# Hand-synchronised kernel for a quantised 3×3 convolution block followed by a spectral convolution block, both with group norm and residual

A Trainium2 kernel in raw Bass, reviewed for correctness before it was run.

## The reference

~~~python
import numpy as np
import jax
import jax.numpy as jnp
def _softmax(x, axis=-1):
    return jax.nn.softmax(x, axis=axis)
def _gelu(x):
    return jax.nn.gelu(x, approximate=True)
def _silu(x):
    return jax.nn.silu(x)
def _sigmoid(x):
    return jax.nn.sigmoid(x)
def _layernorm(x, axis=-1, eps=1e-5):
    m = jnp.mean(x, axis=axis, keepdims=True)
    v = jnp.var(x, axis=axis, keepdims=True)
    return (x - m) / jnp.sqrt(v + eps)
def _scatter_add(tgt, idx, src, axis=0):
    return tgt.at[idx].add(src)
def _segment_sum(src, seg, n):
    return jax.ops.segment_sum(src, seg, n)
kernel_name = 'mk_conv_preact_d2_conv_nchw32_e1a23c'
def setup_inputs(seed: int = 0):
    np.random.seed(seed)
    _w = jnp.asarray
    def _rec_inputs():
        import jax
        import jax.numpy as jnp
        _gk = jax.random.key(seed)
        x = -7.109e-05 + 0.9999 * jax.random.normal(jax.random.fold_in(_gk, 1), (8, 32, 512, 512), jnp.float32)
        return x
    x = _rec_inputs()
    def _L0_conv_setup():
        import jax, jax.numpy as jnp
        import numpy as np
        from jax import lax
        MAXV = 127.0
        def _quantize_per_tensor(t):
            s = jnp.max(jnp.abs(t))
            q = jnp.clip(jnp.round(t * (MAXV / s)), -MAXV, MAXV)
            return (q, s)
        key = jax.random.key(seed)
        k1, k2, k3 = jax.random.split(key, 3)
        x = jax.random.normal(k1, (8, 32, 512, 512), dtype=jnp.float32)
        weight = jax.random.normal(k2, (32, 32, 3, 3), dtype=jnp.float32) * 0.06
        bias = jax.random.normal(k3, (32,), dtype=jnp.float32) * 0.05
        return {'x': x, 'weight': weight, 'bias': bias}
    _L0_conv_all = _L0_conv_setup()
    _L0_conv_in = {k: v for k, v in _L0_conv_all.items() if k in ('weight', 'bias', )}
    del _L0_conv_all
    def _L1_conv_setup():
        import jax, jax.numpy as jnp
        import numpy as np
        B, DV, NX, NY = (8, 32, 256, 256)
        KX, KY = (16, 16)
        key = jax.random.key(seed)
        k1, k2, k3 = jax.random.split(key, 3)
        x = jax.random.normal(k1, (B, DV, NX, NY), dtype=jnp.float32)
        R_real = jax.random.uniform(k2, (DV, DV, 2 * KX, KY), dtype=jnp.float32)
        R_imag = jax.random.uniform(k3, (DV, DV, 2 * KX, KY), dtype=jnp.float32)
        return {'x': x, 'R_real': R_real, 'R_imag': R_imag}
    _L1_conv_all = _L1_conv_setup()
    _L1_conv_in = {k: v for k, v in _L1_conv_all.items() if k in ('R_real', 'R_imag', )}
    del _L1_conv_all
    return {
        "x": x,
        "L0_conv_weight": _L0_conv_in["weight"],
        "L0_conv_bias": _L0_conv_in["bias"],
        "L1_conv_R_real": _L1_conv_in["R_real"],
        "L1_conv_R_imag": _L1_conv_in["R_imag"],
    }
def reference(x, L0_conv_weight, L0_conv_bias, L1_conv_R_real, L1_conv_R_imag):
    import jax
    import jax.numpy as jnp
    def _L0_conv_ref(x, weight, bias):
        import jax, jax.numpy as jnp
        import numpy as np
        from jax import lax
        MAXV = 127.0
        def _quantize_per_tensor(t):
            s = jnp.max(jnp.abs(t))
            q = jnp.clip(jnp.round(t * (MAXV / s)), -MAXV, MAXV)
            return (q, s)
        qx, sx = _quantize_per_tensor(x)
        qw, sw = _quantize_per_tensor(weight)
        out = lax.conv_general_dilated(qx, qw, window_strides=(1, 1), padding=((1, 1), (1, 1)), dimension_numbers=('NCHW', 'OIHW', 'NCHW'))
        out = out * (sx * sw / (MAXV * MAXV))
        return out + bias.reshape(1, -1, 1, 1)
    def _L1_conv_ref(x, R_real, R_imag):
        import jax, jax.numpy as jnp
        import numpy as np
        B, DV, NX, NY = (8, 32, 256, 256)
        KX, KY = (16, 16)
        nX, nY = (x.shape[-2], x.shape[-1])
        kX = R_real.shape[2] // 2
        kY = R_real.shape[3]
        xf = jnp.fft.rfft2(x, norm='ortho')
        ix = jnp.concatenate([jnp.arange(kX), nX - kX + jnp.arange(kX)])
        xc = xf[:, :, ix, :kY]
        R = jax.lax.complex(R_real, R_imag)
        y = jnp.einsum('ijab,ejab->eiab', R, xc)
        out_f = jnp.zeros_like(xf).at[:, :, ix, :kY].set(y)
        return jnp.fft.irfft2(out_f, s=(nX, nY), norm='ortho')
    def _gn(v, G=16, eps=1e-5):
        B_, C_, H_, W_ = v.shape
        g = v.reshape(B_, G, C_ // G, H_, W_)
        m = jnp.mean(g, axis=(2, 3, 4), keepdims=True)
        s = jnp.var(g, axis=(2, 3, 4), keepdims=True)
        return ((g - m) / jnp.sqrt(s + eps)).reshape(v.shape)
    def _ln_c(v, eps=1e-6):
        m = jnp.mean(v, axis=1, keepdims=True)
        s = jnp.var(v, axis=1, keepdims=True)
        return (v - m) / jnp.sqrt(s + eps)
    def _ln_t(v, eps=1e-5):
        m = jnp.mean(v, axis=-1, keepdims=True)
        s = jnp.var(v, axis=-1, keepdims=True)
        return (v - m) / jnp.sqrt(s + eps)
    def _to_tokens(v):
        B_, C_, H_, W_ = v.shape
        return v.reshape(B_, C_, H_ * W_).transpose(0, 2, 1)
    def _from_tokens(t, like):
        B_, C_, H_, W_ = like.shape
        return t.transpose(0, 2, 1).reshape(B_, C_, H_, W_)
    x = x + _L0_conv_ref(_gn(x), L0_conv_weight, L0_conv_bias)
    x = x + _L1_conv_ref(_gn(x), L1_conv_R_real, L1_conv_R_imag)
    return x
_drawn_inputs = setup_inputs
def setup_inputs(seed=0):
    import zlib
    import numpy as np
    out = dict(_drawn_inputs(seed))
    spreads = {}
    factors = {}
    for name, (base, spread) in spreads.items():
        noise = np.random.default_rng([zlib.crc32(name.encode()), seed]).standard_normal(out[name].shape)
        drawn = base * np.exp(spread * noise) if base else spread * noise
        out[name] = jnp.asarray(drawn.astype(out[name].dtype))
    for name, factor in factors.items():
        out[name] = (out[name] * factor).astype(out[name].dtype)
    return out
~~~

## The kernel

A first version; none has passed the check yet.

The kernel runs both residual blocks on one core with explicit semaphores. Group statistics come first. The convolution then runs as exact bf16 integer matmuls over four-row groups packed on 128 partitions, and x1 is stored to DRAM. The spectral block is a truncated DFT written as matmuls along h and w, with the second group norm folded into the spectra, a per-mode complex channel mix, and a two-matmul inverse added to x1. One ring, one reused `area` and eight PSUM banks carry all phases.

~~~python
import numpy as np
import concourse.bass as bass
from concourse import mybir
from contextlib import ExitStack
F32 = mybir.dt.float32
BF16 = mybir.dt.bfloat16
ALU = mybir.AluOpType
ACT = mybir.ActivationFunctionType
AXX = mybir.AxisListType.X
ds = bass.ds
C = 32
HW = 512
GC = 2
NG = C // GC
KM = 16
NJ = 4
MAGIC = 12582912.0
QMAX = 127.0
EPS = 1e-5
WP = HW + 4
NS = KM + 1
NK = 2 * NS
def build(nc, x, wt, bias, rt, eh, ew, gj, ei, ident, mean, gsel, bsel, pair, edge, out):
    B = x.shape[0]
    NB = min(4, B)
    HB = B // NB
    NT = B * NG
    GT = B * C
    CT = NB * C
    FT = GC * HW * HW // 128
    NCH = HW // 16
    T = B * NCH
    SL = 8
    NBODY = T // SL
    BPB = NCH // SL
    SH = BPB.bit_length() - 1
    FC = NJ * HW
    x1 = nc.dram_tensor("x1_scratch", [B, C, HW, HW], F32, kind="Internal").ap()
    x_groups = x.rearrange("b (g c) (p h) w -> (b g) (c p) (h w)", c=GC, p=64)
    x_rows = x.rearrange("b c (n g r) w -> b n r c g w", g=4, r=4)
    x1_rows = x1.rearrange("b c (n g r) w -> b n r c g w", g=4, r=4)
    x1_chan = x1.rearrange("b c (p j) w -> (b c) p (j w)", j=NJ)
    out_chan = out.rearrange("b c (p j) w -> (b c) p (j w)", j=NJ)
    ctx = ExitStack()
    with ctx:
        def sb(name, shape, dt=F32):
            return ctx.enter_context(nc.sbuf_tensor(name, shape, dt))
        def sem(name):
            return ctx.enter_context(nc.semaphore(name))
        ring = sb("ring", [128, SL * FC])
        area = sb("area", [128, max(NJ * NK * CT, 7 * FT // 2)])
        x2 = sb("x2", [128, KM * KM * 2 * B])
        spec = sb("spec", [128, 2 * 2 * KM * KM])
        dtab = sb("dtab", [128, NK * 2 * KM])
        yz = sb("yz", [64, 4 * HW])
        ymix = sb("ymix", [C, 2 * 2 * 2 * B * 2 * KM])
        eh_s = sb("eh_s", [128, NJ * NK])
        ew_s = sb("ew_s", [128, 4 * 2 * KM])
        gj_s = sb("gj_s", [64, NJ * 128])
        ei_s = sb("ei_s", [2 * KM, HW])
        id_s = sb("id_s", [128, 128])
        mean_s = sb("mean_s", [128, 128])
        gsel_s = sb("gsel_s", [NT, 128])
        bsel_s = sb("bsel_s", [NT, B])
        pair_s = sb("pair_s", [128, 128])
        edge_s = sb("edge_s", [128, 2 * NBODY])
        ones_s = sb("ones_s", [1, 128])
        stat = sb("stat", [128, 4 * NT])
        bnst = sb("bnst", [128, 2 * NJ * 6])
        mv = sb("mv", [128, (GT + 1) * 2])
        mv1 = sb("mv1", [128, 4])
        wst = sb("wst", [128, 3 * 128 + 3 * 128])
        wq = sb("wq", [128, 3 * 128], BF16)
        wqb = sb("wqb", [64, 3 * 128], BF16)
        bcol = sb("bcol", [128, 1])
        dev = sb("dev", [128, 256])
        sc = sb("sc", [128, 40])
        qtab = sb("qtab", [128, 2 * B])
        rhs_t = sb("rhs_t", [NT, 2 * B])
        ps = [ctx.enter_context(nc.psum_tensor(f"ps{k}", [128, 2048], F32)) for k in range(2)]
        def bank(k, p=128):
            return ps[k // 4][0:p, (k % 4) * 512:(k % 4 + 1) * 512]
        junk_v = area[:, 0:FT // 2]
        junk_a = area[:, FT // 2:FT // 2 + FT]
        sqs = area[:, 3 * FT // 2:7 * FT // 2].rearrange("p (s f) -> p s f", s=2)
        qn = 16 * WP // 2
        q = area[:, 0:qn].bitcast(BF16).rearrange("p (g w) -> p g w", g=16)
        qb = area[0:64, qn:2 * qn].bitcast(BF16).rearrange("p (g w) -> p g w", g=16)
        u = area[:, 2 * qn:2 * qn + 2 * FC].rearrange("p (s f) -> p s f", s=2)
        yt = area[:, 0:NJ * NK * CT].rearrange("p (v k c) -> p v k c", v=4, k=NK)
        tmix = area[0:2 * KM, 0:GT * 64]
        r_s = ring[:, 4 * FC:8 * FC].rearrange("p (m i) -> p m i", i=C)
        def xslot(k):
            return ring[:, k * FC:(k + 1) * FC]
        def gslot(k):
            return ring[:, k * FT:(k + 1) * FT]
        x2v = x2[:].rearrange("p (m c) -> p m c", c=2 * B)
        def specv(ri, half, b4):
            n = KM * KM
            return spec[32 * b4:32 * b4 + 32, (2 * ri + half) * n:(2 * ri + half + 1) * n]
        def mixv(n, kk, ri):
            return bank(2 * (n % 2) + kk, C)[:, 0:32 * B].rearrange("p (y r b) -> p r b y", y=KM, r=2)[:, ri]
        ymix_v = ymix[:].rearrange("p (s k o b r y) -> p s k o b r y", s=2, k=2, o=2, b=B, r=2)
        def ymixv(n, kk, o, ri):
            return ymix_v[:, n % 2, kk, o, :, ri]
        def turnv(n, kk, o):
            return bank(4 + 2 * (n % 2) + kk, 2 * KM)[:, o * B * C:(o + 1) * B * C]
        def tmixv(n, kk, o):
            v = tmix.rearrange("p (t o x) -> p t o x", o=2, x=2 * KM)
            return v[:, :, o, 2 * n + kk]
        s_const = sem("constants_landed")
        s_rl = sem("r_landed")
        s_g_in = [sem(f"group_landed{k}") for k in range(4)]
        s_asum = sem("act_sum_done")
        s_dsum = sem("dve_sum_done")
        s_mean = sem("group_mean_done")
        s_nmean = sem("negmean_copied")
        s_sq = sem("squares_done")
        s_max = sem("largest_square_done")
        s_ones = sem("ones_done")
        s_dch = sem("dve_chain")
        s_f1p = sem("f1_pe")
        s_f1d = sem("f1_dve")
        s_f1a = sem("f1_act")
        s_wst0 = sem("weights_cleared")
        s_wl = sem("weights_landed")
        s_x_in = [sem(f"chunk_landed{k}") for k in range(SL)]
        s_x_out = [sem(f"chunk_stored{k}") for k in range(SL)]
        s_u = sem("scaled_done")
        s_r = sem("rounded_done")
        s_q = sem("quantised_done")
        s_xb = sem("bias_added")
        s_conv = sem("conv_done")
        s_ev = sem("x1_done")
        s_c_in = [sem(f"channel_landed{k}") for k in range(4)]
        s_bn = sem("bn_stats_done")
        s_ag = sem("bn_aggr_done")
        s_mv = sem("x1_stats_kept")
        s_h = sem("h_transform_done")
        s_he = sem("h_transform_copied")
        s_tr = sem("transposed")
        s_te = sem("transposed_copied")
        s_w2 = sem("w_transform_done")
        s_we = sem("w_transform_copied")
        s_mvt = sem("x1_stats_transposed")
        s_cm = sem("channel_means_ready")
        s_gm = sem("group_means_done")
        s_cv = sem("channel_variances_ready")
        s_gv = sem("group_variances_done")
        s_ve = sem("x1_variances_ready")
        s_rt = sem("x1_roots_ready")
        s_sp = sem("spectra_done")
        s_xv = sem("x2_from_vector")
        s_xa = sem("x2_from_scalar")
        s_mx = sem("mixed")
        s_mev = sem("mixed_copied_vector")
        s_mea = sem("mixed_copied_scalar")
        s_mt = sem("mixed_transposed")
        s_mtv = sem("mixed_transposed_copied_vector")
        s_mta = sem("mixed_transposed_copied_scalar")
        s_e_in = [sem(f"x1_landed{k}") for k in range(SL)]
        s_e_out = [sem(f"out_stored{k}") for k in range(SL)]
        s_tz = sem("z_weights_done")
        s_z = sem("z_done")
        s_ze = sem("z_copied")
        s_o = sem("inverse_done")
        s_add = sem("out_done")
        NCONST = 10
        block = ctx.enter_context(nc.Block())
        @block.sync
        def _(sp):
            for dst, src in ((eh_s[:], eh), (ew_s[:], ew), (gj_s[:], gj), (ei_s[:], ei), (id_s[:], ident), (mean_s[:], mean),
                             (gsel_s[:], gsel), (bsel_s[:], bsel), (pair_s[:], pair), (edge_s[:], edge)):
                sp.dma_start(dst, src).then_inc(s_const, 16)
            for k in range(4):
                sp.dma_start(gslot(k), x_groups[k]).then_inc(s_g_in[k], 16)
            with sp.Fori(1, NT // 4) as i:
                for k in range(4):
                    sp.wait_ge(s_sq, i * 4 + (k - 3))
                    sp.dma_start(gslot(k), x_groups[ds(i * 4 + k, 1)].rearrange("o p f -> (o p) f")).then_inc(
                        s_g_in[k], 16)
            def load(k, b, m):
                for r in range(4):
                    sp.dma_start(xslot(k)[32 * r:32 * r + 32, :].rearrange("p (g w) -> p g w", g=4),
                                 x_rows[ds(b, 1), ds(m * SL + k, 1), r].rearrange("o q c g w -> (o q c) g w")
                                 ).then_inc(s_x_in[k], 16)
            sp.wait_ge(s_sq, NT)
            for k in range(SL):
                load(k, 0, 0)
            with sp.Fori(1, NBODY) as i:
                for k in range(SL):
                    sp.wait_ge(s_x_out[k], i * 64)
                    load(k, (i >> SH).with_bounds(min_val=0, max_val=B - 1), (i & (BPB - 1)).with_bounds(min_val=0, max_val=BPB - 1))
            for k in range(SL):
                sp.wait_ge(s_x_out[k], NBODY * 64)
            for k in range(4):
                sp.dma_start(xslot(k), x1_chan[k]).then_inc(s_c_in[k], 16)
            sp.dma_start(ring[:, 4 * FC:8 * FC], rt).then_inc(s_rl, 16)
            with sp.Fori(1, GT // 4) as i:
                for k in range(4):
                    sp.wait_ge(s_bn, i * 4 + (k - 3))
                    sp.wait_ge(s_h, i * 4 + (k - 3))
                    sp.dma_start(xslot(k), x1_chan[ds(i * 4 + k, 1)].rearrange("o p f -> (o p) f")).then_inc(
                        s_c_in[k], 16)
            sp.wait_ge(s_bn, GT)
            sp.wait_ge(s_h, GT)
            for k in range(SL):
                if k == 4:
                    sp.wait_ge(s_mx, KM)
                sp.dma_start(xslot(k), x1_chan[k]).then_inc(s_e_in[k], 16)
            with sp.Fori(1, GT // SL) as i:
                for k in range(SL):
                    sp.wait_ge(s_e_out[k], i * 16)
                    sp.dma_start(xslot(k), x1_chan[ds(i * SL + k, 1)].rearrange("o p f -> (o p) f")).then_inc(
                        s_e_in[k], 16)
            for k in range(SL):
                sp.wait_ge(s_e_out[k], (GT // SL) * 16)
        @block.gpsimd
        def _(pool):
            nc.gpsimd.memset(wst[:], 0.0).then_inc(s_wst0, 1)
            pool.wait_ge(s_wst0, 1)
            wm = wst[:, 0:384].rearrange("p (v m) -> p v m", v=3)
            wb = wst[0:64, 384:768].rearrange("p (v m) -> p v m", v=3)
            for r in range(4):
                for ro in range(max(0, r - 1), min(4, r + 2)):
                    pool.dma_start(wm[32 * r:32 * r + 32, :, 32 * ro:32 * ro + 32],
                                   wt[:, r - ro + 1]).then_inc(s_wl, 16)
                pool.dma_start(bcol[32 * r:32 * r + 32, :], bias).then_inc(s_wl, 16)
            pool.dma_start(wb[0:32, :, 96:128], wt[:, 2]).then_inc(s_wl, 16)
            pool.dma_start(wb[32:64, :, 0:32], wt[:, 0]).then_inc(s_wl, 16)
        NWL = (10 + 4 + 2) * 16
        def col(k, p=128):
            return sc[0:p, k:k + 1]
        def st(n, c):
            return stat[:, ds(c + n * NT, 1)] if not isinstance(c, int) else stat[:, n * NT + c:n * NT + c + 1]
        @block.scalar
        def _(act):
            def group_sum(k, landed, n):
                act.wait_ge(s_g_in[k], landed)
                act.activation(junk_a, gslot(k), ACT.Identity, accum_out=st(0, n)).then_inc(s_asum, 1)
            def squares(k, n, free):
                act.wait_ge(s_mean, n + 1)
                act.activation(st(1, n), bank(k)[:, 0:1], ACT.Copy).then_inc(s_nmean, 1)
                act.wait_ge(s_nmean, n + 1)
                if free:
                    act.wait_ge(s_max, n - 1)
                act.activation(sqs[:, k % 2], gslot(k), ACT.Square, bias=st(1, n),
                               accum_out=st(2, n)).then_inc(s_sq, 1)
            for k in range(4):
                if k % 2 == 0:
                    group_sum(k, 16, k)
                if k:
                    squares(k - 1, k - 1, k - 1 >= 2)
            with act.Fori(1, NT // 4) as i:
                for k in range(4):
                    if k % 2 == 0:
                        group_sum(k, i * 16 + 16, i * 4 + k)
                    squares((k - 1) % 4, i * 4 + (k - 1), True)
            squares(3, NT - 1, True)
            act.wait_ge(s_f1d, 1)
            act.activation(sc[0:NT, 7:9], sc[0:NT, 5:7], ACT.Sqrt).then_inc(s_f1a, 1)
            def bias_add(k, done):
                act.wait_ge(s_u, done + 1)
                act.activation(xslot(k), xslot(k), ACT.Identity, bias=bcol[:, 0:1]).then_inc(s_xb, 1)
            def store(k, done, b, m):
                act.wait_ge(s_ev, done + 1)
                for r in range(4):
                    act.dma_start(x1_rows[ds(b, 1), ds(m * SL + k, 1), r].rearrange("o q c g w -> (o q c) g w"),
                                  xslot(k)[32 * r:32 * r + 32, :].rearrange("p (g w) -> p g w", g=4)
                                  ).then_inc(s_x_out[k], 16)
            act.wait_ge(s_wl, NWL)
            for k in range(SL):
                bias_add(k, k)
                if k >= 2:
                    store(k - 2, k - 2, 0, 0)
            with act.Fori(1, NBODY) as i:
                b, m = (i >> SH).with_bounds(min_val=0, max_val=B - 1), (i & (BPB - 1)).with_bounds(min_val=0, max_val=BPB - 1)
                h = i - 1
                bp, mp = (h >> SH).with_bounds(min_val=0, max_val=B - 1), (h & (BPB - 1)).with_bounds(min_val=0, max_val=BPB - 1)
                for k in range(SL):
                    bias_add(k, i * SL + k)
                    if k >= 2:
                        store(k - 2, i * SL + (k - 2), b, m)
                    else:
                        store(k + 6, i * SL + (k - 2), bp, mp)
            for k in (6, 7):
                store(k, T - SL + k, B - 1, BPB - 1)
            for hb in range(HB):
                n0 = hb * CT
                with act.Fori(0, CT // 4) as i:
                    for k in range(4):
                        act.wait_ge(s_h, i * 4 + (n0 + k + 1))
                        act.activation(yz[0:NK, k * HW:(k + 1) * HW], bank(k % 2, NK),
                                       ACT.Copy).then_inc(s_he, 1)
                act.wait_ge(s_ve, hb + 1)
                act.activation(col(7, CT), col(5, CT), ACT.Sqrt).then_inc(s_rt, 1)
                act.wait_ge(s_sp, hb + 1)
                for b4 in range(NB):
                    b = hb * NB + b4
                    for half in range(2):
                        p0 = 64 * half + 32
                        act.activation(x2v[p0:p0 + 32, :, b], specv(1, half, b4), ACT.Copy, scale=-1.0)
                        last = act.activation(x2v[p0:p0 + 32, :, B + b], specv(0, half, b4), ACT.Copy)
                last.then_inc(s_xa, 1)
            def mixed_copy(n):
                act.wait_ge(s_mx, n + 1)
                if n >= 2:
                    act.wait_ge(s_mt, n - 1)
                act.activation(ymixv(n, 1, 0, 0), mixv(n, 1, 0), ACT.Copy)
                act.activation(ymixv(n, 1, 0, 1), mixv(n, 1, 1), ACT.Copy)
                act.activation(ymixv(n, 1, 1, 0), mixv(n, 1, 1), ACT.Copy)
                act.activation(ymixv(n, 1, 1, 1), mixv(n, 1, 0), ACT.Copy, scale=-1.0).then_inc(s_mea, 1)
            def turned_copy(n):
                act.wait_ge(s_mt, n + 1)
                act.activation(tmixv(n, 1, 0), turnv(n, 1, 0), ACT.Copy)
                act.activation(tmixv(n, 1, 1), turnv(n, 1, 1), ACT.Copy).then_inc(s_mta, 1)
            for n in range(KM):
                mixed_copy(n)
                if n:
                    turned_copy(n - 1)
            turned_copy(KM - 1)
            def z_weights(k, t):
                act.activation(yz[0:2 * KM, 2 * HW + 64 * (k % 2):2 * HW + 64 * (k % 2) + 64],
                               tmix[:, ds(t * 64, 64)], ACT.Copy).then_inc(s_tz, 1)
            def z_copy(k, t):
                act.wait_ge(s_z, t + 1)
                act.activation(yz[0:64, (k % 2) * HW:(k % 2 + 1) * HW], bank(4 + k % 2, 64),
                               ACT.Copy).then_inc(s_ze, 1)
            def e_store(k, t):
                act.wait_ge(s_add, t * 2 + 2)
                act.dma_start(out_chan[ds(t, 1)].rearrange("o p f -> (o p) f"), xslot(k)).then_inc(s_e_out[k], 16)
            act.wait_ge(s_mta, KM)
            act.wait_ge(s_mtv, KM)
            z_weights(0, 0)
            z_weights(1, 1)
            for k in range(SL):
                z_copy(k, k)
                if k >= 2:
                    e_store(k - 2, k - 2)
                z_weights(k, k + 2)
            with act.Fori(1, GT // SL - 1) as i:
                for k in range(SL):
                    z_copy(k, i * SL + k)
                    e_store((k - 2) % SL, i * SL + (k - 2))
                    z_weights(k, i * SL + (k + 2))
            for k in range(SL):
                t = GT - SL + k
                z_copy(k, t)
                e_store((k - 2) % SL, t - 2)
                if t + 2 < GT:
                    z_weights(k, t + 2)
            e_store(6, GT - 2)
            e_store(7, GT - 1)
        @block.vector
        def _(dve):
            chain = [0]
            def link(ins):
                chain[0] += 1
                ins.then_inc(s_dch, 1)
                dve.wait_ge(s_dch, chain[0])
            link(nc.vector.memset(ones_s[:], 1.0))
            def group_sum(k, landed, n):
                dve.wait_ge(s_g_in[k], landed)
                nc.vector.scalar_tensor_tensor(out=junk_v, in0=gslot(k)[:, 0:FT // 2], scalar=0.0,
                                               in1=gslot(k)[:, FT // 2:FT], op0=ALU.add, op1=ALU.add,
                                               accum_out=st(0, n)).then_inc(s_dsum, 1)
            def largest(k, n):
                dve.wait_ge(s_sq, n + 1)
                nc.vector.tensor_reduce(st(3, n), sqs[:, k % 2], AXX, ALU.max).then_inc(s_max, 1)
            for k in range(4):
                if k % 2:
                    group_sum(k, 16, k)
                if k:
                    largest(k - 1, k - 1)
            with dve.Fori(1, NT // 4) as i:
                for k in range(4):
                    if k % 2:
                        group_sum(k, i * 16 + 16, i * 4 + k)
                    largest((k - 1) % 4, i * 4 + (k - 1))
            largest(3, NT - 1)
            def newton(n, w):
                v, r, t, y = (sc[0:n, c:c + w] for c in (5, 7, 9, 11))
                link(nc.vector.reciprocal(t, r))
                link(nc.vector.tensor_tensor(y, v, t, ALU.mult))
                link(nc.vector.tensor_tensor(y, y, r, ALU.add))
                link(nc.vector.tensor_scalar(y, y, 0.5, None, ALU.mult))
                link(nc.vector.reciprocal(col(13, n), col(11, n)))
            dve.wait_ge(s_f1p, 1)
            nm, sq, mxs = (bank(0, NT)[:, 128 * n:128 * n + 128] for n in range(3))
            link(nc.vector.tensor_copy(col(1, NT), nm[:, 0:1]))
            link(nc.vector.tensor_reduce(col(2, NT), sq, AXX, ALU.add))
            link(nc.vector.tensor_scalar(col(5, NT), col(2, NT), 1.0 / (128 * FT), EPS, ALU.mult, ALU.add))
            link(nc.vector.tensor_reduce(col(3, NT), mxs, AXX, ALU.max))
            nc.vector.tensor_scalar(col(6, NT), col(3, NT), 1.0e-34, None, ALU.max).then_inc(s_f1d, 1)
            dve.wait_ge(s_f1a, 1)
            newton(NT, 2)
            nc.vector.tensor_tensor(col(15, NT), col(12, NT), col(13, NT), ALU.mult).then_inc(s_f1d, 1)
            dve.wait_ge(s_wl, NWL)
            nc.vector.tensor_reduce(col(16), wst[:], AXX, ALU.max, apply_absolute_value=True).then_inc(s_f1d, 1)
            dve.wait_ge(s_f1p, 2)
            link(nc.vector.tensor_reduce(col(17, 1), bank(1, 1)[:, 0:NT], AXX, ALU.max))
            link(nc.vector.tensor_reduce(col(18, 1), bank(1, 1)[:, 128:256], AXX, ALU.max))
            link(nc.vector.reciprocal(sc[0:1, 20:22], sc[0:1, 17:19]))
            link(nc.vector.tensor_scalar(sc[0:1, 20:22], sc[0:1, 20:22], QMAX, None, ALU.mult))
            link(nc.vector.tensor_tensor(col(22, 1), col(17, 1), col(18, 1), ALU.mult))
            nc.vector.tensor_scalar(col(22, 1), col(22, 1), 1.0 / (QMAX * QMAX), None, ALU.mult).then_inc(s_f1d, 1)
            dve.wait_ge(s_f1p, 3)
            link(nc.vector.tensor_copy(sc[:, 24:27], bank(2)[:, 0:3]))
            link(nc.vector.tensor_tensor(col(27, NT), col(13, NT), col(24, NT), ALU.mult))
            nc.vector.tensor_scalar(rhs_t[:, 0:B], bsel_s[:], col(1, NT), None, ALU.mult)
            nc.vector.tensor_scalar(rhs_t[:, B:2 * B], bsel_s[:], col(27, NT), None, ALU.mult).then_inc(s_f1d, 1)
            link(nc.vector.tensor_scalar(wst[:], wst[:], col(25), None, ALU.mult))
            nc.vector.tensor_scalar(wq[:], wst[:, 0:384], MAGIC, MAGIC, ALU.add, ALU.subtract)
            link(nc.vector.tensor_scalar(wqb[:], wst[0:64, 384:768], MAGIC, MAGIC, ALU.add, ALU.subtract))
            dve.wait_ge(s_f1p, 4)
            link(nc.vector.tensor_copy(qtab[:], bank(3)[:, 0:2 * B]))
            dve.wait_ge(s_sq, NT)
            link(nc.vector.memset(q[:], 0.0))
            link(nc.vector.memset(qb[:], 0.0))
            def quantise(k, done, first_in, b, i):
                if first_in is not None:
                    dve.wait_ge(s_x_in[k], first_in)
                us = u[:, k % 2]
                mcol = qtab[:, ds(b, 1)]
                acol = qtab[:, ds(b + B, 1)]
                nc.vector.tensor_scalar(us, xslot(k), mcol, acol, ALU.add, ALU.mult).then_inc(s_u, 1)
                dve.wait_ge(s_u, done + 1)
                g0 = 4 * (k % 4)
                nc.vector.tensor_scalar(q[:, g0:g0 + 4, 2:2 + HW], us.rearrange("p (g w) -> p g w", g=4), MAGIC, MAGIC,
                                        ALU.add, ALU.subtract).then_inc(s_r, 1)
                dve.wait_ge(s_r, done + 1)
                if k == 0:
                    nc.vector.tensor_scalar(qb[0:32, 15, :], q[0:32, 0, :], edge_s[0:32, ds(i, 1)], None, ALU.mult)
                elif k == 4:
                    nc.vector.tensor_copy(qb[0:32, 15, :], q[0:32, 0, :])
                if k % 4 == 0:
                    nc.vector.tensor_copy(qb[0:32, 0:3, :], q[0:32, 1:4, :])
                else:
                    nc.vector.tensor_copy(qb[0:32, g0 - 1:g0 + 3, :], q[0:32, g0:g0 + 4, :])
                if k == 7:
                    nc.vector.tensor_scalar(qb[32:64, 0, :], q[96:128, 15, :], edge_s[96:128, ds(i + NBODY, 1)], None,
                                            ALU.mult)
                elif k == 3:
                    nc.vector.tensor_copy(qb[32:64, 0, :], q[96:128, 15, :])
                if k % 4 == 3:
                    nc.vector.tensor_copy(qb[32:64, 13:16, :], q[96:128, 12:15, :]).then_inc(s_q, 1)
                else:
                    nc.vector.tensor_copy(qb[32:64, g0 + 1:g0 + 5, :], q[96:128, g0:g0 + 4, :]).then_inc(s_q, 1)
            def combine(k, done):
                dve.wait_ge(s_conv, done + 1)
                dve.wait_ge(s_xb, done + 1)
                nc.vector.scalar_tensor_tensor(out=xslot(k), in0=ps[k % 2][:], scalar=col(26), in1=xslot(k),
                                               op0=ALU.mult, op1=ALU.add).then_inc(s_ev, 1)
            for k in range(SL):
                quantise(k, k, 64, 0, 0)
                if k >= 2:
                    combine(k - 2, k - 2)
            with dve.Fori(1, NBODY) as i:
                b = (i >> SH).with_bounds(min_val=0, max_val=B - 1)
                for k in range(SL):
                    quantise(k, i * SL + k, i * 64 + 64, b, i)
                    combine((k - 2) % SL, i * SL + (k - 2))
            nc.vector.memset(qb[0:32, 15, :], 0.0).then_inc(s_q, 1)
            combine(6, T - 2)
            combine(7, T - 1)
            def statistics(k, landed, n):
                dve.wait_ge(s_c_in[k], landed)
                o = (k % 2) * NJ * 6
                for j in range(NJ):
                    ins = nc.vector.bn_stats(bnst[:, o + 6 * j:o + 6 * j + 6], xslot(k)[:, j * HW:(j + 1) * HW])
                ins.then_inc(s_bn, 1)
                dve.wait_ge(s_bn, n + 1)
                if not isinstance(n, int) or n >= 1:
                    dve.wait_ge(s_ag, n)
                o2 = 2 * ((k + 1) % 2)
                nc.vector.tensor_copy(mv[:, ds(n * 2, 2)], mv1[:, o2:o2 + 2])
                nc.vector.bn_aggr(mv1[:, 2 * (k % 2):2 * (k % 2) + 2], bnst[:, o:o + NJ * 6]).then_inc(s_ag, 1)
            def keep_turned(k, n, c):
                dve.wait_ge(s_tr, n + 1)
                nc.vector.tensor_copy(yt[:, :, :, ds(c, 1)],
                                      bank(2 + k % 2)[:, 0:4 * NK].rearrange("p (v k o) -> p v k o", v=4, o=1)
                                      ).then_inc(s_te, 1)
            link(nc.vector.memset(mv1[:], 0.0))
            for hb in range(HB):
                n0 = hb * CT
                for k in range(4):
                    statistics(k, n0 * 4 + 16, n0 + k)
                    if k >= 2:
                        keep_turned(k, n0 + k - 2, k - 2)
                with dve.Fori(1, CT // 4) as i:
                    for k in range(4):
                        statistics(k, i * 16 + (n0 * 4 + 16), i * 4 + (n0 + k))
                        keep_turned(k, i * 4 + (n0 + k - 2), i * 4 + (k - 2))
                keep_turned(0, n0 + CT - 2, CT - 2)
                keep_turned(1, n0 + CT - 1, CT - 1)
                dve.wait_ge(s_ag, n0 + CT)
                nc.vector.tensor_copy(mv[:, 2 * (n0 + CT):2 * (n0 + CT) + 2], mv1[:, 2:4]).then_inc(s_mv, 1)
                dve.wait_ge(s_mvt, hb + 1)
                mt, vt = bank(7, CT)[:, 0:128], bank(7, CT)[:, 128:256]
                link(nc.vector.tensor_reduce(col(0, CT), mt, AXX, ALU.add))
                nc.vector.tensor_scalar(col(1, CT), col(0, CT), 1.0 / 128, None, ALU.mult).then_inc(s_cm, 1)
                dve.wait_ge(s_cm, hb + 1)
                link(nc.vector.tensor_scalar(dev[0:CT, 0:128], mt, col(1, CT), None, ALU.subtract))
                link(nc.vector.tensor_tensor(dev[0:CT, 128:256], dev[0:CT, 0:128], dev[0:CT, 0:128], ALU.mult))
                link(nc.vector.tensor_tensor(dev[0:CT, 0:128], dev[0:CT, 128:256], vt, ALU.add))
                link(nc.vector.tensor_reduce(col(2, CT), dev[0:CT, 0:128], AXX, ALU.add))
                link(nc.vector.tensor_scalar(col(3, CT), col(2, CT), 1.0 / 128, None, ALU.mult))
                dve.wait_ge(s_gm, hb + 1)
                link(nc.vector.tensor_tensor(col(31, CT), col(1, CT), bank(2, CT)[:, 0:1], ALU.subtract))
                link(nc.vector.tensor_tensor(col(32, CT), col(31, CT), col(31, CT), ALU.mult))
                nc.vector.tensor_tensor(col(33, CT), col(32, CT), col(3, CT), ALU.add).then_inc(s_cv, 1)
                dve.wait_ge(s_gv, hb + 1)
                nc.vector.tensor_scalar(col(5, CT), bank(7, CT)[:, 0:1], EPS, None, ALU.add).then_inc(s_ve, 1)
                dve.wait_ge(s_rt, hb + 1)
                newton(CT, 1)
                dve.wait_ge(s_w2, hb + 1)
                for k0, k1 in ((0, 16), (16, 32), (32, NK)):
                    last = nc.vector.tensor_scalar(dtab[0:CT, k0 * 32:k1 * 32], bank(4 + k0 // 16, CT)[:, 0:(k1 - k0) * 32],
                                                   col(13, CT), None, ALU.mult)
                last.then_inc(s_we, 1)
                dve.wait_ge(s_we, hb + 1)
                if hb:
                    dve.wait_ge(s_xa, hb)
                v = dtab[0:CT, :].rearrange("p (k o y) -> p k o y", o=2, y=KM)
                sv = spec[0:CT, :].rearrange("p (r h k y) -> p r h k y", r=2, h=2, k=KM)
                nc.vector.tensor_tensor(sv[:, 0, 0], v[:, 0:KM, 0], v[:, NS:NS + KM, 1], ALU.subtract)
                nc.vector.scalar_tensor_tensor(out=sv[:, 1, 0], in0=v[:, NS:NS + KM, 0], scalar=-1.0,
                                               in1=v[:, 0:KM, 1], op0=ALU.mult, op1=ALU.subtract)
                nc.vector.tensor_tensor(sv[:, 0, 1], v[:, 1:NS, 0], v[:, NS + 1:NK, 1], ALU.add)
                link(nc.vector.tensor_tensor(sv[:, 1, 1], v[:, NS + 1:NK, 0], v[:, 1:NS, 1], ALU.subtract))
                nc.vector.tensor_scalar(spec[0:CT, 0:1], col(31, CT), float(HW), col(13, CT), ALU.mult,
                                        ALU.mult).then_inc(s_sp, 1)
                dve.wait_ge(s_sp, hb + 1)
                for b4 in range(NB):
                    b = hb * NB + b4
                    for half in range(2):
                        p0 = 64 * half
                        nc.vector.tensor_copy(x2v[p0:p0 + 32, :, b], specv(0, half, b4))
                        last = nc.vector.tensor_copy(x2v[p0:p0 + 32, :, B + b], specv(1, half, b4))
                last.then_inc(s_xv, 1)
            def mixed_copy(n):
                dve.wait_ge(s_mx, n + 1)
                if n >= 2:
                    dve.wait_ge(s_mt, n - 1)
                nc.vector.tensor_copy(ymixv(n, 0, 0, 0), mixv(n, 0, 0))
                nc.vector.tensor_copy(ymixv(n, 0, 0, 1), mixv(n, 0, 1))
                nc.vector.tensor_copy(ymixv(n, 0, 1, 0), mixv(n, 0, 1))
                nc.vector.tensor_scalar(ymixv(n, 0, 1, 1), mixv(n, 0, 0), -1.0, None, ALU.mult).then_inc(s_mev, 1)
            def turned_copy(n):
                dve.wait_ge(s_mt, n + 1)
                nc.vector.tensor_copy(tmixv(n, 0, 0), turnv(n, 0, 0))
                nc.vector.tensor_copy(tmixv(n, 0, 1), turnv(n, 0, 1)).then_inc(s_mtv, 1)
            for n in range(KM):
                mixed_copy(n)
                if n:
                    turned_copy(n - 1)
            turned_copy(KM - 1)
            with dve.Fori(0, GT // SL) as i:
                for k in range(SL):
                    dve.wait_ge(s_e_in[k], i * 16 + 16)
                    for hj in range(2):
                        dve.wait_ge(s_o, i * (2 * SL) + (2 * k + hj + 1))
                        half = xslot(k)[:, hj * 2 * HW:(hj + 1) * 2 * HW]
                        nc.vector.tensor_tensor(half, ps[0][:, hj * 2 * HW:(hj + 1) * 2 * HW], half,
                                                ALU.add).then_inc(s_add, 1)
        @block.tensor
        def _(pe):
            mm = nc.tensor.matmul
            pe.wait_ge(s_const, 16 * NCONST)
            with pe.Fori(0, NT // 4) as i:
                for k in range(4):
                    pe.wait_ge(s_dsum if k % 2 else s_asum, i * 2 + (k // 2 + 1))
                    mm(bank(k)[:, 0:1], mean_s[:], st(0, i * 4 + k), start=True, stop=True).then_inc(s_mean, 1)
            pe.wait_ge(s_sq, NT)
            pe.wait_ge(s_max, NT)
            for n in range(3):
                last = nc.tensor.transpose(bank(0, NT)[:, 128 * n:128 * n + 128],
                                           stat[:, (n + 1) * NT:(n + 2) * NT], id_s[:])
            last.then_inc(s_f1p, 1)
            pe.wait_ge(s_f1d, 3)
            nc.tensor.transpose(bank(1, 1)[:, 0:NT], col(15, NT), id_s[0:NT, 0:NT])
            nc.tensor.transpose(bank(1, 1)[:, 128:256], col(16), id_s[:]).then_inc(s_f1p, 1)
            pe.wait_ge(s_f1d, 4)
            mm(bank(2)[:, 0:3], ones_s[:], sc[0:1, 20:23], start=True, stop=True).then_inc(s_f1p, 1)
            pe.wait_ge(s_f1d, 5)
            mm(bank(3)[:, 0:2 * B], gsel_s[:], rhs_t[:], start=True, stop=True).then_inc(s_f1p, 1)
            def conv(k, t, free):
                pe.wait_ge(s_q, t + 2)
                if free:
                    pe.wait_ge(s_ev, t - 1)
                g0 = 4 * (k % 4)
                for dw in range(3):
                    for g in range(4):
                        mm(bank(4 * (k % 2) + g), wq[:, dw * 128:(dw + 1) * 128], q[:, g0 + g, 1 + dw:1 + dw + HW],
                           start=(dw == 0), stop=False)
                for dw in range(3):
                    for g in range(4):
                        last = mm(bank(4 * (k % 2) + g), wqb[:, dw * 128:(dw + 1) * 128],
                                  qb[:, g0 + g, 1 + dw:1 + dw + HW], start=False, stop=(dw == 2))
                last.then_inc(s_conv, 1)
            for k in range(SL):
                conv(k, k, k >= 2)
            with pe.Fori(1, NBODY) as i:
                for k in range(SL):
                    conv(k, i * SL + k, True)
            def along_h(k, landed, n):
                pe.wait_ge(s_c_in[k], landed)
                if not isinstance(n, int) or n >= 2:
                    pe.wait_ge(s_he, n - 1)
                if not isinstance(n, int) or n >= 4:
                    pe.wait_ge(s_te, n - 3)
                for j in range(NJ):
                    last = mm(bank(k % 2, NK), eh_s[:, j * NK:(j + 1) * NK], xslot(k)[:, j * HW:(j + 1) * HW],
                              start=(j == 0), stop=(j == NJ - 1))
                last.then_inc(s_h, 1)
            def turn(k):
                for v in range(4):
                    last = nc.tensor.transpose(bank(2 + k % 2)[:, v * NK:(v + 1) * NK],
                                               yz[0:NK, k * HW + v * 128:k * HW + (v + 1) * 128],
                                               id_s[0:NK, 0:NK])
                last.then_inc(s_tr, 1)
            pe.wait_ge(s_ev, T)
            for hb in range(HB):
                n0 = hb * CT
                for k in range(4):
                    along_h(k, n0 * 4 + 16, n0 + k)
                    if k >= 2:
                        turn(k - 2)
                with pe.Fori(1, CT // 4) as i:
                    for k in range(4):
                        along_h(k, i * 16 + (n0 * 4 + 16), i * 4 + (n0 + k))
                        turn((k - 2) % 4)
                for k in (2, 3):
                    n = n0 + CT - 4 + k
                    pe.wait_ge(s_he, n + 1)
                    pe.wait_ge(s_te, n - 1)
                    turn(k)
                pe.wait_ge(s_mv, hb + 1)
                mvv = mv[:].rearrange("p (t s) -> p t s", s=2)
                for s_ in range(2):
                    last = nc.tensor.transpose(bank(7, CT)[:, 128 * s_:128 * s_ + 128], mvv[:, n0 + 1:n0 + CT + 1, s_], id_s[:])
                last.then_inc(s_mvt, 1)
                pe.wait_ge(s_te, n0 + CT)
                if hb:
                    pe.wait_ge(s_we, hb)
                for kx in range(NK):
                    for v in range(4):
                        last = mm(bank(4 + kx // 16, CT)[:, (kx % 16) * 32:(kx % 16) * 32 + 32], yt[:, v, kx, :],
                                  ew_s[:, v * 32:(v + 1) * 32], start=(v == 0), stop=(v == 3))
                last.then_inc(s_w2, 1)
                pe.wait_ge(s_cm, hb + 1)
                mm(bank(2, CT)[:, 0:1], pair_s[0:CT, 0:CT], col(1, CT), start=True, stop=True).then_inc(s_gm, 1)
                pe.wait_ge(s_cv, hb + 1)
                mm(bank(7, CT)[:, 0:1], pair_s[0:CT, 0:CT], col(33, CT), start=True, stop=True).then_inc(s_gv, 1)
            def mix(n):
                if n >= 2:
                    pe.wait_ge(s_mev, n - 1)
                    pe.wait_ge(s_mea, n - 1)
                half, k = divmod(2 * n, KM)
                for m in range(2 * KM):
                    md = k * KM + m
                    last = mm(bank(2 * (n % 2) + m // KM, C)[:, m % KM * 2 * B:(m % KM + 1) * 2 * B], r_s[64 * half:64 * half + 64, md, :],
                              x2v[64 * half:64 * half + 64, md, :], start=True, stop=True)
                last.then_inc(s_mx, 1)
            def turn_mixed(n):
                pe.wait_ge(s_mev, n + 1)
                pe.wait_ge(s_mea, n + 1)
                if n >= 2:
                    pe.wait_ge(s_mtv, n - 1)
                    pe.wait_ge(s_mta, n - 1)
                for kk in range(2):
                    for o in range(2):
                        for b in range(B):
                            last = nc.tensor.transpose(turnv(n, kk, o)[:, b * C:(b + 1) * C],
                                                       ymix_v[:, n % 2, kk, o, b].rearrange("p r y -> p (r y)"),
                                                       id_s[0:C, 0:C])
                last.then_inc(s_mt, 1)
            pe.wait_ge(s_rl, 16)
            pe.wait_ge(s_xv, HB)
            pe.wait_ge(s_xa, HB)
            for n in range(KM):
                mix(n)
                if n:
                    turn_mixed(n - 1)
            turn_mixed(KM - 1)
            def along_w(k, t, n):
                pe.wait_ge(s_tz, n + 1)
                if not isinstance(n, int) or n >= 2:
                    pe.wait_ge(s_ze, n - 1)
                mm(bank(4 + k % 2, 64), yz[0:2 * KM, 2 * HW + 64 * (k % 2):2 * HW + 64 * (k % 2) + 64], ei_s[:],
                   start=True, stop=True).then_inc(s_z, 1)
            def inverse(k, n):
                pe.wait_ge(s_ze, n + 1)
                for hj in range(2):
                    if not isinstance(n, int) or n >= 1:
                        pe.wait_ge(s_add, n * 2 + (hj - 1))
                    for j in (2 * hj, 2 * hj + 1):
                        last = mm(bank(j), gj_s[:, j * 128:(j + 1) * 128], yz[0:64, (k % 2) * HW:(k % 2 + 1) * HW],
                                  start=True, stop=True)
                    last.then_inc(s_o, 1)
            for k in range(SL):
                along_w(k, None, k)
                if k:
                    inverse(k - 1, k - 1)
            with pe.Fori(1, GT // SL) as i:
                for k in range(SL):
                    along_w(k, None, i * SL + k)
                    inverse((k - 1) % SL, i * SL + (k - 1))
            inverse(SL - 1, GT - 1)
def constants(B):
    f = np.float64
    th = 2 * np.pi / HW
    p, j, w = np.arange(128), np.arange(NJ), np.arange(HW)
    h = NJ * p[:, None] + j[None, :]
    k = np.arange(NS)
    eh = np.concatenate([np.cos(th * h[..., None] * k), np.sin(th * h[..., None] * k)], -1).reshape(128, NJ * NK)
    ky = np.arange(KM)
    a = th * w.reshape(4, 128).T[..., None] * ky
    ew = (np.concatenate([np.cos(a), np.sin(a)], -1) / HW).reshape(128, 4 * 2 * KM)
    kx = np.concatenate([np.arange(KM), -np.arange(1, KM + 1)])
    a = th * kx[:, None, None] * h.T[None]
    gj = np.concatenate([np.cos(a), -np.sin(a)]).reshape(64, NJ * 128)
    cy = np.where(ky == 0, 1.0, 2.0)[:, None] / HW
    a = th * ky[:, None] * w
    ei = np.concatenate([cy * np.cos(a), -cy * np.sin(a)])
    t, r = np.arange(B * NG), np.arange(128)
    gsel = (t[:, None] % NG) == (r[None, :] % C) // GC
    bsel = (t[:, None] // NG) == np.arange(B)
    pair = ((r[:, None] // GC) == (r[None, :] // GC)) / f(GC)
    nbody = B * 4
    i = np.arange(nbody)
    edge = np.tile(np.concatenate([i % 4 != 0, (i + 1) % 4 != 0]), (128, 1))
    return {n: np.ascontiguousarray(v, dtype=np.float32) for n, v in dict(
        eh=eh, ew=ew, gj=gj, ei=ei, ident=np.eye(128), mean=np.full((128, 128), -1.0 / (GC * HW * HW)), gsel=gsel, bsel=bsel, pair=pair, edge=edge).items()}
def kernel(x, L0_conv_weight, L0_conv_bias, L1_conv_R_real, L1_conv_R_imag):
    import concourse.bacc as bacc
    from concourse.bass_utils import run_bass_kernel_spmd
    nc = bacc.Bacc("TRN2", target_bir_lowering=False, num_devices=1)
    B = x.shape[0]
    R = np.stack([np.asarray(L1_conv_R_real), np.asarray(L1_conv_R_imag)])
    R = np.stack([R[:, :, :, :KM], R[:, :, :, :KM - 1:-1]])
    R = R.transpose(0, 1, 3, 4, 5, 2).reshape(128, KM * KM * C)
    arrays = dict(x=np.asarray(x), wt=np.asarray(L0_conv_weight).transpose(1, 2, 3, 0),
                  bias=np.asarray(L0_conv_bias).reshape(C, 1), rt=R, **constants(B))
    feed, aps = {}, {}
    for name, a in arrays.items():
        feed[f"in_{name}"] = np.ascontiguousarray(a)
        aps[name] = nc.dram_tensor(f"in_{name}", list(a.shape), F32, kind="ExternalInput").ap()
    out = nc.dram_tensor("out", list(x.shape), F32, kind="ExternalOutput").ap()
    build(nc, **aps, out=out)
    r = run_bass_kernel_spmd(nc, [feed], core_ids=[0])
    return r.results[0]["out"]
~~~

## The check

The check is the build for the chip, then a run in the instruction-level simulator with its race detector on. The run must end, and the outputs must be finite and agree with the reference within bounds. The ways it can end:

A. it passes
B. a data race: two accesses to the same memory (SBUF, PSUM or DRAM) that nothing orders, a PSUM bank conflict among them
C. a semaphore race: a wait that different increments can meet, or an increment or clear that is not ordered with a wait and can change what the wait sees
D. deadlock or hang: instructions wait on each other for ever, whether the build finds the cycle, the simulator stops, or the run times out
E. NaN or inf turns up in an output or on the way
F. wrong values: finite, but they differ from the reference by more than the check allows
G. a read of memory that was never written or still holds another tile's data, or an access out of bounds
H. the build refuses the kernel: no space, an operand or instruction that the hardware rules do not allow, or a check of the builder such as low-precision accumulation
I. the chip stops the program with an error

## The review, before the run

Sizes: B=8, NT=128, GT=256, CT=128, HB=2, T=256, NBODY=32. SBUF comes to about 190 KiB per partition, which fits. PSUM is exactly eight banks.

**Group statistics.**
- A slot reload waits `s_sq >= i*4 + (k - 3)`. Square n waits for mean n, and PE waits for the ACT or DVE sum before it, so both readers are covered.
- `sqs` has two slots. `s_max >= n - 1` means the maximum of n-2 is done.
- Bank k is rewritten only after the reload chain, so ACT has already copied it.
- PE waits `i * 2 + (k // 2 + 1)` on both `s_asum` and `s_dsum`, which matches two sums per engine per trip.

**Convolution, the riskiest reuse.**
- `q` holds four chunks. `quantise(t)` runs after `combine(t-3)`, which waits `s_conv >= t-2`, so convs up to t-3 are finished.
- `quantise(t)` also writes the first `qb[32:64]` row of chunk t+1, last read by conv t-3. That read is just covered.
- Conv t needs the next chunk's row 0, and `s_q >= t + 2` supplies it. The closing memset of `qb[0:32, 15, :]` provides increment 257 for conv 255.
- The edge factors give zero at i%4==0 for the row below and at (i+1)%4==0 for the row above, so images do not leak into each other.
- Columns 1 to 514 of 516 are read. The pads are cleared by memset and copied along with each row.
- Weight blocks use kh = r-ro+1, and the two halo blocks use kh 2 and 0. `NWL` is 16 DMAs, matching 10+4+2.
- PSUM: conv t waits for combine t-2 and uses the other half from combine t-1.
- Slots: four loads and four stores of 16 each give the 64s in the waits. The x1 reads wait for 2048 on every `s_x_out`.
- Integer products sum to at most 127·127·288, about 4.6M, which is exact in fp32. A few rounding flips against the reference cost about 0.003 each.

**Forward DFT.**
- Banks 0/1 are freed by `s_he >= n-1`, and banks 2/3 by `s_te >= n-3` before `turn(n-2)`.
- `yz` has four slots. `along_h(n)` follows `turn(n-4)` in PE order, so ACT's overwrite is safe.
- `mv` is shifted by one. The copy waits `s_ag >= n`, and the explicit copy at the end of each half fills that half's last entry, 128 and then 256.
- The second half's rewrite of entry 128 comes after `s_mvt`.
- Many closed groups share banks 4 to 6. `start` clears written bits and leaves data, as the Trainium skill's page "PSUM — Partial Sum Buffer" states, so finished columns survive.
- `yt` overlays `q` only after conv 256. `spec` is rewritten only after `s_xa`.

**Mixing and inverse.**
- The signs of the spectra and the x2 rows give RrXr−RiXi and RrXi+RiXr. The reversed half of R matches kx = −1…−16 in `gj`.
- The DC entry is (mean−group mean)·512·rstd, which is right for the ortho transform.
- DVE and ACT read different banks of each pair. Their `tmix` writes interleave element by element but never share an element.
- R sits in slots 4 to 7 until `s_mx` reaches 16, and the x1 reload waits for that.
- `along_w(t)` follows `inverse(t-2)`, which protects `yz`. The `z_weights` slot is freed by `s_z >= t+1`.
- `inverse` waits `s_add >= 2n-1`, then 2n, so it never writes the bank pair being added.

**Same-engine dependences.** The Trainium skill's page "VectorE: DVE Perf Modes" says the drain does not make a read after write safe. Every such pair found has a wait between, such as `link`, `s_u`, `s_r`, `s_bn`, `s_ag`, `s_we`, `s_sp`, `s_cm` or `s_nmean`. `link` is never called inside a dynamic loop, so its Python count stays true.

**Deadlock.** Priming ACT with two `z_weights` and running two chunks ahead in the conv leaves no cycle. At body 1, the slot 6 load needs store 6, which needs combine 6, which follows quantise 8 on slot 0; slot 0 is already free.

**Uninitialised reads.** `wst`, `q`, `qb` and `mv1` are cleared. x2, `ymix` and `tmix` are fully written before use.

**Least trusted place.** Register-indexed pointer scalars and accumulator outputs, such as `bias=st(1, n)`, `qtab[:, ds(b, 1)]` and `accum_out=st(0, n)`, depend on builder support that the code alone does not prove. Next is the interleaved `tmix` write, if the detector were coarse.

Chances: A 68%, B 8%, C 3%, D 3%, E 2%, F 6%, G 2%, H 7%, I 1%.

Forecast: A

## The result

The version passed the check.

## Why

The run ended, the race detector was silent and the values agreed. No earlier try and no run with a part left out is shown. What follows is therefore read from the code with B = 8, and every slip named is not run.

**Halo rows in `qb`.** `quantise(t)` writes the first `qb[32:64]` row of chunk t+1. Four chunks share the buffer, so that row was last read by conv t-3. On the Vector queue `combine(t-3)` comes before `quantise(t)`, and its `dve.wait_ge(s_conv, done + 1)` needs t-2 finished convs, which is exactly conv t-3. Moving `combine` back by one more chunk would leave conv t-3 unordered against this write.

**The chunk ahead.** Conv t needs row 0 of chunk t+1, and `pe.wait_ge(s_q, t + 2)` asks for it. With t + 1 the read of `qb[0:32, g0+3]` would race with the copy. The last conv, t = 255, waits for 257, and 256 calls of `quantise` give 256. The closing `nc.vector.memset(qb[0:32, 15, :], 0.0).then_inc(s_q, 1)` gives the last increment and also the zero row below the last image. Without it PE would wait for ever.

**Convolution banks and ring slots.** `pe.wait_ge(s_ev, t - 1)` means that combine t-2 has emptied the four banks conv t reuses. Each slot has its own semaphores. Four DMAs of 16 per trip match `i * 64` and `i * 64 + 64`, so a wait passes only on full counts.

**Spectral banks.** `along_h(n)` waits `s_he` at n-1 for banks 0/1 and `s_te` at n-3, which frees the bank that `turn(n-2)` writes next. Across the two halves, `pe.wait_ge(s_we, hb)` guards banks 4 to 6. `dve.wait_ge(s_w2, hb + 1)` keeps `yt` from being overwritten while PE still reads it, and `dve.wait_ge(s_xa, hb)` guards `spec`.

**Shifted statistics.** `statistics` stores the previous channel's result, so channel n lands in entry n+1. PE transposes `mvv[:, n0 + 1:n0 + CT + 1, s_]`, with the same shift. Reading from n0 would give each channel the statistics of the channel before it, and channel 0 the zeros that `mv1` was cleared to; every entry read would still be a written one.

**Inverse.** For half `hj` of channel n the wait is `n * 2 + (hj - 1)`, which is the add that emptied the same two banks for channel n-1. While DVE reads one pair, PE cannot write that pair.

**Vector read-after-write.** `link` counts in Python, and no call to it sits in a dynamic loop, so its waits stay true. Inside the loops `s_u`, `s_r`, `s_bn` and `s_ag` do the work with trip-dependent values.

**Numbers.** Quantised values stay within 127 and are exact in bf16. Products sum to at most 127·127·288 = 4,645,152, below 2^24, so the fp32 sum is exact. `MAGIC` rounds to nearest even, as the reference's `round` does. `newton` refines the square roots. The DC entry is overwritten after a `link`, as `(mean − group mean)·512·rstd`.

The pass does not settle the margin on the error, nor which waits are stricter than needed.

## On a chip

The simulator pass does not show speed, and nothing shown measures it, or the fp32 matmuls and table functions on a chip, for this kernel. The square root is one place to look, since the Trainium skill's page "ScalarE: Activation LUTs" gives it a very loose error budget, and in the code the `newton` step is what covers that. No run on a chip is shown.

## The review in hindsight

The forecast was right. A step that mattered was the count in "last read by conv t-3. That read is just covered", together with "The closing memset of `qb[0:32, 15, :]` provides increment 257 for conv 255". Neither wait has an increment to spare, and both were worked out with numbers rather than taken on trust.

The doubt about register-indexed pointer scalars and accumulator outputs was fair, since the code alone cannot show builder support; the pass closes it. The interleaved `tmix` write also raised no report.

Some reuses between the halves were left out, two of them in the w transform. Banks 4 to 6 are written again in the second half under `pe.wait_ge(s_we, hb)`, and `yt` is refilled behind `dve.wait_ge(s_w2, hb + 1)`. Between the halves the review named entry 128 of `mv` and the `spec` guard; on banks 4 to 6 it spoke of the surviving columns, and on `yt` of the overlay on `q`. Both lines were there to quote.

## What to carry to other kernels

In a hand-synchronised pipeline where a step also writes its neighbour's halo, find the last reader of the old contents of each row written, and check that the wait before the write covers that reader and not only the step's own slot. Count increments to the very last trip: a consumer that waits for the item after its own needs one extra increment at the end. Where a phase runs twice over the same banks and buffers, check the guards between the two passes as well as those inside each. For DMA, check that each slot in flight has its own semaphore, or that the wait takes the total of all the DMAs that share one, as on `s_const` and `s_wl` here; that each wait asks for the full count; and that a slot's next transfer is issued only after that wait has passed, so that one transfer cannot stand in for another.
